# A change to a kernel

A Trainium2 kernel in Tile. Each change is traced through the code before it is run; then its result is given, and at the end why.

## The inputs

The reference program's inputs, by name, type and shape:

~~~text
x: float32 [4, 512, 512]
ctx_1024: float32 [4, 512, 256]
L0_attn_Wq: float32 [512, 512]
L0_attn_Wk: float32 [512, 512]
L0_attn_Wv: float32 [512, 512]
L0_attn_Wo: float32 [512, 512]
L0_attn_splat_positions: float32 [16, 8, 32]
L0_attn_splat_directions: float32 [16, 8, 32]
L0_attn_splat_log_scales: float32 [16, 8]
L0_attn_splat_log_amplitudes: float32 [16, 8]
L0_attn_directional_strength: float32 []
L0_attn_gsa_strength: float32 []
L0_xattn_in_proj_w: float32 [512, 256]
L0_xattn_conv_w: float32 [512, 4]
L0_xattn_conv_b: float32 [512]
L0_xattn_x_proj_w: float32 [48, 512]
L0_xattn_dt_proj_w: float32 [512, 16]
L0_xattn_dt_proj_b: float32 [512]
L0_xattn_A_log: float32 [512, 16]
L0_xattn_D: float32 [512]
L0_ffn_w_gate_up: float32 [4096, 512]
L0_ffn_w_proj: float32 [512, 2048]
~~~

## The kernel

This version passes the check below. Parts that the changes do not touch are left out, as marked.

~~~python
import math
from contextlib import ExitStack
import numpy as np
import concourse.bass as bass
import concourse.tile as tile
from concourse import mybir
from concourse.masks import make_identity
from concourse._compat import with_exitstack
F32 = mybir.dt.float32
F32R = mybir.dt.float32r
BF16 = mybir.dt.bfloat16
F16 = mybir.dt.float16
I16 = mybir.dt.int16
AF = mybir.ActivationFunctionType
ALU = mybir.AluOpType
AX = mybir.AxisListType
PSUM = bass.MemoryType.PSUM
DRAM = bass.MemoryType.DRAM
B, S, HID = 4, 512, 512
NH, NS, D = 16, 8, 32
DM, DI, NST, DTR = 256, 512, 16, 16
# ... lines 22 to 27 stand in the diff
def _shape_constants():
# ... lines 29 to 38 stand in the diff
    for c in range(4):
# ... lines 40 to 49 stand in the diff
@with_exitstack
def tile_decoder_layer(
    ctx: ExitStack,
    tc: tile.TileContext,
    x: bass.AP,
# ... lines 55 to 75 left out
    wpT: bass.AP,
    cst: bass.AP,
    out: bass.AP,
):
    nc = tc.nc
# ... lines 81 to 87 stand in the diff
    nc.sync.dma_start(cs, cst)
# ... lines 89 to 105 stand in the diff
    nc.vector.memset(poshalf, 0.5)
    a_sb = const.tile([P, 4, NST], F32, name="a_sb")
    cw_sb = const.tile([P, 4, 4], F32, name="cw_sb")
# ... lines 109 to 122 stand in the diff
    nc.scalar.activation(a_sb, a_sb, AF.Exp)
    nc.vector.tensor_scalar(a_sb, a_sb, -1.0, None, ALU.mult)
    da = [const.tile([P, 2, S], F32, name=f"da{i}") for i in range(3)]
    for t in da:
        nc.gpsimd.memset(t[:, :, 0:1], 0.0)
# ... lines 128 to 137 stand in the diff
    def mamba_prep(b):
        ct = mpool.tile([P, 2, S], F32, tag="ct", name=f"ct{b}")
# ... lines 140 to 146 stand in the diff
                )
            ue = u[:, eb, :]
            nc.scalar.activation(
                ue, ps, AF.Identity, bias=cb_sb[:, eb : eb + 1], scale=cw_sb[:, eb, 3:4]
            )
            for t in (2, 1, 0):
                sh = 3 - t
                nc.vector.scalar_tensor_tensor(
                    ue[:, sh:], ps[:, : S - sh], cw_sb[:, eb, t : t + 1], ue[:, sh:], ALU.mult, ALU.add
# ... lines 156 to 167 stand in the diff
        ai = mpool.tile([P, 4, S], F32, tag="dbu", bufs=3, name=f"ai{b}")
# ... lines 169 to 200 stand in the diff
        for hf in range(2):
            dat = da[(2 * (16 * b + n) + hf) % 3]
            for i in range(2):
                eb = 2 * hf + i
                nc.scalar.activation(
                    dat[:, i, 1:], delta[:, eb, 1:], AF.Exp, scale=a_sb[:, eb, n : n + 1]
                )
            hh = h[:, 2 * hf : 2 * hf + 2, :].rearrange("p k l -> p (k l)")
# ... lines 209 to 215 stand in the diff
            yield from mamba_prep(b)
            for n in range(NST):
# ... lines 218 to 237 stand in the diff
        nc.vector.tensor_tensor(m, m, s, ALU.is_gt)
        nc.vector.tensor_tensor(s, s, a, ALU.subtract)
        nc.vector.tensor_tensor(a, a, s, ALU.add)
        nc.vector.tensor_tensor(a, a, m, ALU.mult)
        nc.vector.tensor_scalar(w.bitcast(I16), w.bitcast(I16), -0x8000, None, ALU.bitwise_and)
        nc.vector.tensor_tensor(w.bitcast(I16), w.bitcast(I16), a.bitcast(I16), ALU.bitwise_or)
        nc.sync.dma_start(dst, w3)
    bones = const.tile([P, P], BF16, name="bones")
    nc.vector.memset(bones, 0.0)
    nc.vector.memset(bones[0:64, 0:64], 1.0 / 64)
    nc.vector.memset(bones[64:128, 64:128], 1.0 / 64)
    def quant_stream(qp, psf):
        for f in range(4):
            for k in range(4):
                quant_tile(
                    qp, psf, wguT[k * P : (k + 1) * P, f * 1024 : (f + 1) * 1024], guq[k][f], f"g{k}_{f}"
                )
                yield 1.0
        for f in range(8):
            quant_tile(
                qp, psf, wpT[f * 256 : (f + 1) * 256, :].rearrange("(a p) d -> p a d", p=P), wpq[f], f"p{f}"
            )
            yield 1.0
    class Stream:
        def __init__(self, gen, total):
            self.gen, self.total, self.at, self.live = gen, total, 0.0, True
        def step(self):
            try:
                self.at += next(self.gen)
            except StopIteration:
                self.live = False
                self.at = self.total
        def advance(self, frac):
            while self.live and self.at < frac * self.total:
                self.step()
        def finish(self):
            while self.live:
                self.step()
    mam = Stream(mamba_stream(), 4 * (14 + 16 * 7.0))
    actx = ExitStack()
# ... lines 278 to 294 stand in the diff
        for k in range(4):
            raw = pool.tile([P, HID], F32, tag="raw", bufs=2, name=f"w{nm}raw{k}")
            nc.sync.dma_start(raw, w_[k * P : (k + 1) * P, :])
            nc.scalar.copy(hi[:, k, :], raw)
            nc.vector.tensor_tensor(lo[:, k, :], raw, hi[:, k, :].bitcast(F32), ALU.subtract)
        return hi, lo
    def split_x(pool, b, key):
        xhi = pool.tile([P, 4, S], F32R, tag="xhi", name=f"xhi{key}{b}")
        xlo = pool.tile([P, 4, S], F32R, tag="xlo", name=f"xlo{key}{b}")
        for k in range(4):
            raw = pool.tile([P, S], F32, tag="raw", bufs=2, name=f"xraw{key}{b}_{k}")
            nc.sync.dma_start(raw, xT[k * P : (k + 1) * P, b * S : (b + 1) * S])
            nc.scalar.copy(xhi[:, k, :], raw)
            nc.vector.tensor_tensor(xlo[:, k, :], raw, xhi[:, k, :].bitcast(F32), ALU.subtract)
        return xhi, xlo
    def mm3(ps, whi, wlo, xhi, xlo, first, last):
        nc.tensor.matmul(ps, whi, xhi, start=first, stop=False)
        nc.tensor.matmul(ps, whi, xlo, start=False, stop=False)
        nc.tensor.matmul(ps, wlo, xhi, start=False, stop=last)
    p_at = 0.0
    P_TOTAL = 4 * 38 + 4 * 80 + 4 * 85.0
# ... lines 316 to 335 stand in the diff
        dn = qk.tile([P, D], F32, name="dn")
        nc.sync.dma_start(pn, pos)
        nc.sync.dma_start(dn, dirs)
        sq2 = qk.tile([P, 2], F32, name="sq2")
        t32 = qk.tile([P, D], F32, name="t32")
        for i, v_ in enumerate((pn, dn)):
            nc.vector.tensor_tensor(t32, v_, v_, ALU.mult)
            nc.vector.tensor_reduce(sq2[:, i : i + 1], t32, AX.X, ALU.add)
        nc.gpsimd.tensor_tensor(sq2, sq2, poshalf, ALU.pow)
# ... lines 345 to 352 left out
        nc.vector.tensor_tensor(t32, pn, dn, ALU.mult)
        nc.vector.tensor_reduce(npd, t32, AX.X, ALU.add)
        nc.vector.tensor_scalar(npd, npd, -1.0, None, ALU.mult)
        nc.vector.tensor_scalar(pn, pn, -2.0, None, ALU.mult)
        pmT = qk.tile([P, P], F32, name="pmT")
        dmT = qk.tile([P, P], F32, name="dmT")
        ex = qk.tile([P, 4, D], F32, name="ex")
        for v_, dst in ((pn, pmT), (dn, dmT)):
# ... lines 361 to 367 stand in the diff
        nc.sync.dma_start(nis, lsc)
        nc.scalar.activation(nis, nis, AF.Exp)
        nc.vector.tensor_scalar(nis, nis, 0.3, 1.2, ALU.max, ALU.min)
        nc.vector.tensor_tensor(nis, nis, nis, ALU.mult)
        nc.vector.reciprocal(nis, nis)
        nc.vector.tensor_scalar(nis, nis, -0.5, None, ALU.mult)
        la = qk.tile([NH, NS], F32, name="la")
# ... lines 375 to 382 left out
        lad = dram.tile([P, 1], F32, name="lad")
        nc.sync.dma_start(lad.rearrange("(h n) o -> h (n o)", h=NH), la)
        amp = qk.tile([P, 1], F32, name="amp")
        nc.sync.dma_start(amp, lad)
        sg = qk.tile([P, 2], F32, name="sg")
        nc.sync.dma_start(sg[:, 0:1], bc(dstr, [P, 1]))
        nc.sync.dma_start(sg[:, 1:2], bc(gstr, [P, 1]))
        nc.scalar.activation(sg, sg, AF.Exp, scale=-1.0)
# ... lines 391 to 403 stand in the diff
        nc.vector.tensor_scalar(s1k, dsc, -1.0, 1.0, ALU.mult, ALU.add)
        nc.vector.tensor_tensor(s1q, s1k, amp, ALU.mult)
# ... lines 406 to 413 stand in the diff
            for c in range(4):
                r = slice(32 * c, 32 * c + 32)
                nc.tensor.matmul(tp[r, :], onesbd, sq[:, c, :], start=False, stop=True, skip_group_check=True)
            for c in range(4):
                r = slice(32 * c, 32 * c + 32)
                nc.tensor.matmul(pj[r, :], dmT[:, r], q32[:, c, :], start=True, stop=True, skip_group_check=True)
            d2 = qk.tile([P, S], F32, tag="d2", name=f"d2{nm}{b}")
            pp = qk.tile([P, S], F32, tag="pp", name=f"pp{nm}{b}")
# ... lines 422 to 428 left out
            dst = qan[b] if nm == "q" else qk.tile([P, S], F32, tag="ka", name=f"ka{b}")
            nc.vector.scalar_tensor_tensor(dst, pp, s2, d2, ALU.mult, ALU.add)
            return dst
        def qkv_stream():
            for b in range(B):
                xhi, xlo = split_x(qk, b, "q")
                yield 0.5
                ka = None
                for nm in ("q", "k"):
                    whi, wlo = whl[nm]
# ... lines 439 to 464 stand in the diff
                        ka = affinity(b, "k", q32, sq, s1k, dsc)
# ... lines 466 to 502 stand in the diff
            follow()
    with tc.tile_pool(name="att", bufs=1) as at:
        wo_sb = at.tile([P, 4, HID], F32, name="wo_sb")
        nc.sync.dma_start(wo_sb, wo.rearrange("(k p) h -> p k h", p=P))
        QS = [at.tile([97, 4, S], F32R, name=f"QS{i}") for i in range(2)]
        KS = [at.tile([97, 4, S], F32R, name=f"KS{i}") for i in range(2)]
        one_f = at.tile([97, S], F32, name="one_f")
# ... lines 510 to 514 left out
        dens = {}
        avs = {}
        def load_group(g):
            b, c = divmod(g, 4)
            nc.gpsimd.dma_start(QS[g % 2][0:96], qst[b][c].rearrange("h r f -> r h f"))
            nc.gpsimd.dma_start(KS[g % 2][0:96], kst[b][c].rearrange("h r f -> r h f"))
            vt = at.tile([P, 4, P], F32, tag="vt", bufs=2, name=f"vt{g}")
            nc.sync.dma_start(vt, vd[b][:, :, c * P : (c + 1) * P].rearrange("t p h -> p t h"))
# ... lines 523 to 538 stand in the diff
            nc.gpsimd.dma_start(
                QS[g % 2][96:97].rearrange("o h f -> o (h f)"), mrow
# ... lines 541 to 554 stand in the diff
            if kb == 0:
                avs[g] = ps_a(f"av{g}")
                if c == 0:
                    dens[b] = ps_d(f"den{b}")
            for h in range(4):
                r = slice(32 * h, 32 * h + 32)
                nc.tensor.matmul(
                    avs[g][r, :], vts[g][:, kb, r], pt[:, h, :], start=(kb == 0), stop=(kb == 3), skip_group_check=True
                )
            for h in range(4):
                r = slice(32 * h, 32 * h + 32)
                nc.tensor.matmul(
                    dens[b][r, :], onesel[:, c, :], pt[:, h, :],
                    start=(kb == 0 and c == 0), stop=(kb == 3 and c == 3), skip_group_check=True,
                )
        def att_stream():
            load_group(0)
            mx = at.tile([P, 16], F32, tag="mx", bufs=2, name="mx0")
            for h in range(4):
                score_head(0, h, mx)
            max_row(0, mx)
# ... lines 576 to 585 stand in the diff
                prev = None
                for kb in range(4):
                    pt = unit_scores(g, kb)
                    if prev is not None:
                        unit_values(g, *prev)
                    prev = (kb, pt)
                    if nx and kb < 2:
                        score_head(g + 1, 2 * kb, mx)
                        score_head(g + 1, 2 * kb + 1, mx)
# ... lines 595 to 640 stand in the diff
        quant.finish()
    actx.close()
    fp = ctx.enter_context(tc.tile_pool(name="ffn", bufs=1))
    fps = ctx.enter_context(tc.tile_pool(name="fps", bufs=1, space=PSUM))
    def ps_f(name, shape=(P, 512)):
        return fps.tile(list(shape), F32, tag="f", bufs=3, name=name)
    wgu = fp.tile([P, 4, 2 * FH], BF16, name="wgu")
# ... lines 648 to 688 stand in the diff
                tt = slice(t * P, (t + 1) * P)
# ... lines 690 to 695 stand in the diff
                nc.gpsimd.dma_start(wpt, wpq[j // 2])
            gps, ups = ps_f(f"g{b}_{j}"), ps_f(f"u{b}_{j}")
            for ps, c0 in ((gps, j * P), (ups, FH + j * P)):
                for k in range(4):
                    w_ = wgu[:, k, c0 : c0 + P]
                    nc.tensor.matmul(ps, w_, hi[:, k, :], start=(k == 0), stop=False)
                    nc.tensor.matmul(ps, w_, lo[:, k, :], start=False, stop=(k == 3))
            if pend is not None:
                proj(*pend)
# ... lines 705 to 729 stand in the diff
            nc.vector.scalar_tensor_tensor(y, acc[t], inv[:, t : t + 1], y, ALU.mult, ALU.add)
            layer_norm(fp, y, y, f"3_{b}_{t}")
            nc.sync.dma_start(out[b * S + t * P : b * S + (t + 1) * P, :], y)
        yield 2.0
# ... lines 734 to 756 stand in the diff
    "xT": lambda i: i["x"].reshape(B * S, HID).T,
    "ctxT": lambda i: i["ctx_1024"].transpose(0, 2, 1),
    "wq": lambda i: i["L0_attn_Wq"],
    "wk": lambda i: i["L0_attn_Wk"],
    "wv": lambda i: i["L0_attn_Wv"],
    "wo": lambda i: i["L0_attn_Wo"],
    "pos": lambda i: i["L0_attn_splat_positions"].reshape(P, D),
    "dirs": lambda i: i["L0_attn_splat_directions"].reshape(P, D),
# ... lines 765 to 780 left out
def kernel(**inputs):
# ... lines 782 to 786 left out
    for name, lay in _LAYOUT.items():
        a = np.ascontiguousarray(lay(raw))
        arrays[f"in_{name}_dram"] = a
        args.append(
            nc.dram_tensor(f"in_{name}_dram", a.shape, mybir.dt.from_np(a.dtype), kind="ExternalInput").ap()
        )
    args.append(nc.dram_tensor("out_0_dram", (B * S, HID), F32, kind="ExternalOutput").ap())
# ... lines 794 to 797 left out
~~~

## The check

Each version is built for the chip and then run in the instruction-level simulator with its race detector on. The run must end, and the outputs must be finite and agree with the reference within bounds. A version can fail by a data race, a semaphore race, a deadlock, NaN or inf, wrong values, a read of memory that it has not written, or a refusal by the build. The simulator fills memory that was never written with NaN and refuses most reads of bytes that still belong to an earlier tile. Tile gives a tile its slot at its first write; tiles of one tag take their slots in the order in which the code first writes them, while other ready work may be reordered; a deadlock over slots is found when the kernel is built.

## Change 1, to the kernel above

~~~diff
--- before.py
+++ after.py
@@ -22,6 +22,7 @@
 FH = 2048
 P = 128
 XS = 2048.0
+HS = 0.5 / (XS * XS)
 LN_EPS = 1e-5
 RMS_EPS = float(np.finfo(np.float32).eps)
 SM = 1.0 / math.sqrt(D)
@@ -29,10 +30,6 @@
     r = np.arange(P)
     rc, rj = r // 32, (r // 8) % 4
     m4 = (rj[:, None] == np.arange(4)[None, :]).astype(np.float32)
-    selc = np.zeros((P, 4, P), np.float32)
-    for c in range(4):
-        for j in range(4):
-            selc[32 * j + c, c, 32 * j : 32 * j + 32] = 1.0
     dmap = np.zeros((P, P), np.float32)
     dmap[r, 32 * rj + rc] = 1.0
     onesel = np.zeros((P, 4, 32), np.float32)
@@ -40,10 +37,9 @@
         onesel[:, c, c] = 1.0
     onesel[:, 0, 4:] = 1.0
     onesbd = (r[:, None] // 32 == np.arange(32)[None, :] // 8).astype(np.float32)
+    quad = (r[:, None] % 32 == 0).astype(np.float32)
     return np.ascontiguousarray(
-        np.concatenate(
-            [m4, selc.reshape(P, -1), dmap, dmap.T, onesel.reshape(P, -1), onesbd], axis=1
-        )
+        np.concatenate([m4, dmap, onesel.reshape(P, -1), onesbd, quad], axis=1)
     )
 def bc(ap, shape):
     return ap.to_broadcast(shape)
@@ -81,7 +77,7 @@
     const = ctx.enter_context(tc.tile_pool(name="const", bufs=1))
     dram = ctx.enter_context(tc.tile_pool(name="dram", bufs=1, space=DRAM))
     mpool = ctx.enter_context(tc.tile_pool(name="mam", bufs=1))
-    mps = ctx.enter_context(tc.tile_pool(name="mps", bufs=1, space=PSUM))
+    psum = {}
     ident = const.tile([P, P], F32, name="ident")
     make_identity(nc, ident)
     cs = const.tile([P, cst.shape[1]], F32, name="cs")
@@ -89,17 +85,15 @@
     o = 0
     m4 = cs[:, o : o + 4]
     o += 4
-    selc0 = cs[:, o : o + 512]
-    o += 512
     dmap = cs[:, o : o + P]
-    o += P
-    sel20 = cs[:, o : o + P]
     o += P
     onesel = cs[:, o : o + P].rearrange("p (c m) -> p c m", c=4)
     o += P
     onesbd = cs[:, o : o + 32]
-    ones1 = const.tile([P, 1], F32, name="ones1")
-    nc.vector.memset(ones1, 1.0)
+    o += 32
+    quad = cs[:, o : o + 1]
+    ones32 = const.tile([P, 32], F32, name="ones32")
+    nc.vector.memset(ones32, 1.0)
     neghalf = const.tile([P, 4], F32, name="neghalf")
     nc.vector.memset(neghalf, -0.5)
     poshalf = const.tile([P, 2], F32, name="poshalf")
@@ -109,14 +103,24 @@
     cb_sb = const.tile([P, 4], F32, name="cb_sb")
     dtb_sb = const.tile([P, 4], F32, name="dtb_sb")
     dsk_sb = const.tile([P, 4], F32, name="dsk_sb")
-    xp_sb = const.tile([P, 4, 48], F32, name="xp_sb")
-    dt_sb = const.tile([DTR, DI], F32, name="dt_sb")
+    xp_sb = const.tile([P, 4, P], F32, name="xp_sb")
+    dt_sb = const.tile([80, DI], F32R, name="dt_sb")
     inp_sb = const.tile([P, 2, DI], F32, name="inp_sb")
     nc.sync.dma_start(inp_sb, inpT.rearrange("(k p) e -> p k e", p=P))
     nc.sync.dma_start(cw_sb, cw.rearrange("(k p) t -> p k t", p=P))
     nc.sync.dma_start(cb_sb, cb.rearrange("(k p) o -> p (k o)", p=P))
-    nc.sync.dma_start(xp_sb, xpT.rearrange("(k p) m -> p k m", p=P))
-    nc.sync.dma_start(dt_sb, dtT)
+    nc.gpsimd.memset(xp_sb, 0.0)
+    xpv = xpT.rearrange("(k p) m -> p k m", p=P)
+    for r_ in range(3):
+        nc.sync.dma_start(xp_sb[:, :, 32 * r_ : 32 * r_ + DTR], xpv[:, :, :DTR])
+    nc.sync.dma_start(xp_sb[:, :, 96:], xpv[:, :, DTR:])
+    with tc.tile_pool(name="dtset", bufs=1) as dtp:
+        dtr = dtp.tile([80, DI], F32, name="dtr")
+        nc.gpsimd.memset(dtr, 0.0)
+        for r_ in range(3):
+            nc.sync.dma_start(dtr[32 * r_ : 32 * r_ + DTR, :], dtT)
+        nc.scalar.copy(dt_sb, dtr)
+        nc.vector.tensor_tensor(dt_sb[64:80, :], dtr[64:80, :], dt_sb[64:80, :].bitcast(F32), ALU.subtract)
     nc.sync.dma_start(dtb_sb, dtb.rearrange("(k p) o -> p (k o)", p=P))
     nc.sync.dma_start(dsk_sb, dskip.rearrange("(k p) o -> p (k o)", p=P))
     nc.sync.dma_start(a_sb, alog.rearrange("(k p) n -> p k n", p=P))
@@ -128,10 +132,16 @@
     qst = [[dram.tile([4, 96, S], F32, name=f"qst{b}_{c}") for c in range(4)] for b in range(B)]
     kst = [[dram.tile([4, 96, S], F32, name=f"kst{b}_{c}") for c in range(4)] for b in range(B)]
     vd = [dram.tile([4, P, HID], F32, name=f"vd{b}") for b in range(B)]
-    xdd = [dram.tile([48, S], F32, name=f"xdd{b}") for b in range(B)]
+    xdd = [dram.tile([32, S], F32, name=f"xdd{b}") for b in range(B)]
     accd = [dram.tile([4, P, S], F32, name=f"accd{b}") for b in range(B)]
     x1d = [dram.tile([4, P, HID], F32, name=f"x1d{b}") for b in range(B)]
     x2d = [dram.tile([4, P, HID], F32, name=f"x2d{b}") for b in range(B)]
+    x2hd = [dram.tile([P, 4, S], F16, name=f"x2hd{b}") for b in range(B)]
+    x2ld = [dram.tile([P, 4, S], F16, name=f"x2ld{b}") for b in range(B)]
+    d1d = [dram.tile([P, S], F32, name=f"d1d{b}") for b in range(B)]
+    d2d = [dram.tile([P, S], F32, name=f"d2d{b}") for b in range(B)]
+    r1d = [dram.tile([4, 4, S], F32, name=f"r1d{b}") for b in range(B)]
+    r2d = [dram.tile([4, 4, S], F32, name=f"r2d{b}") for b in range(B)]
     guq = [[dram.tile([P, 1024], BF16, name=f"guq{k}_{f}") for f in range(4)] for k in range(4)]
     wpq = [dram.tile([P, 2, 512], BF16, name=f"wpq{f}") for f in range(8)]
     mst = {}
@@ -140,7 +150,7 @@
         nc.sync.dma_start(ct, ctxT[b].rearrange("(k p) l -> p k l", p=P))
         u = mpool.tile([P, 4, S], F32, tag="u", name=f"u{b}")
         for eb in range(4):
-            ps = mps.tile([P, S], F32, tag="m", name=f"xin{b}_{eb}")
+            ps = psum["m"](f"xin{b}_{eb}")
             for k in range(2):
                 nc.tensor.matmul(
                     ps, inp_sb[:, k, eb * P : (eb + 1) * P], ct[:, k, :], start=(k == 0), stop=(k == 1)
@@ -156,12 +166,15 @@
                 )
             yield 2.0
         nc.scalar.activation(u, u, AF.Silu)
-        xps = mps.tile([48, S], F32, tag="m", name=f"xps{b}")
+        xps = psum["m"](f"xps{b}")
         for eb in range(4):
             nc.tensor.matmul(xps, xp_sb[:, eb, :], u[:, eb, :], start=(eb == 0), stop=(eb == 3))
-        xd = mpool.tile([48, S], F32, tag="xd", name=f"xd{b}")
-        nc.scalar.copy(xd, xps)
-        nc.sync.dma_start(xdd[b], xd)
+        xd = mpool.tile([80, S], F32R, tag="xd", name=f"xd{b}")
+        nc.scalar.copy(xd, xps[0:80, :])
+        nc.vector.tensor_tensor(xd[32:48, :], xps[32:48, :], xd[32:48, :].bitcast(F32), ALU.subtract)
+        xbc = mpool.tile([P, S], F32, tag="e", bufs=2, name=f"xbc{b}")
+        nc.scalar.copy(xbc[96:, :], xps[96:, :])
+        nc.sync.dma_start(xdd[b], xbc[96:, :])
         yield 2.0
         delta = mpool.tile([P, 4, S], F32, tag="delta", name=f"delta{b}")
         du = mpool.tile([P, 4, S], F32, tag="du", name=f"du{b}")
@@ -169,32 +182,29 @@
         for eb in range(4):
             nc.scalar.activation(ai[:, eb, :], u[:, eb, :], AF.Copy, scale=dsk_sb[:, eb : eb + 1])
         nc.sync.dma_start(accd[b].rearrange("k p l -> p k l"), ai)
-        es, ms = [], []
         for eb in range(4):
-            ps = mps.tile([P, S], F32, tag="m", name=f"dps{b}_{eb}")
-            nc.tensor.matmul(ps, dt_sb[:, eb * P : (eb + 1) * P], xd[0:DTR, :], start=True, stop=True)
+            ps = psum["m"](f"dps{b}_{eb}")
+            nc.tensor.matmul(ps, dt_sb[:, eb * P : (eb + 1) * P], xd, start=True, stop=True)
             e = mpool.tile([P, S], F32, tag="e", bufs=2, name=f"e{b}_{eb}")
-            m = mpool.tile([P, S], F32, tag="mx", bufs=2, name=f"m{b}_{eb}")
             db = dtb_sb[:, eb : eb + 1]
+            m, w = du[:, eb, :], delta[:, eb, :]
             nc.scalar.activation(e, ps, AF.Abs, bias=db)
             nc.vector.tensor_scalar(m, ps, db, 0.0, ALU.add, ALU.max)
             nc.scalar.activation(e, e, AF.Exp, scale=-1.0)
-            de = delta[:, eb, :]
-            nc.vector.tensor_scalar(de, e, 1.0, None, ALU.add)
-            nc.vector.scalar_tensor_tensor(e, de, 1.0, e, ALU.subtract, ALU.subtract)
+            nc.vector.tensor_scalar(w, e, 1.0, None, ALU.add)
+            nc.vector.scalar_tensor_tensor(e, w, 1.0, e, ALU.subtract, ALU.subtract)
             nc.gpsimd.tensor_tensor(m, m, e, ALU.subtract)
-            es.append(e)
-            ms.append(m)
-            nc.scalar.activation(de, de, AF.Ln)
-            nc.gpsimd.tensor_tensor(de, de, m, ALU.add)
-            nc.vector.tensor_tensor(du[:, eb, :], de, u[:, eb, :], ALU.mult)
             yield 2.0
+        nc.scalar.activation(delta, delta, AF.Ln)
+        nc.gpsimd.tensor_tensor(delta, delta, du, ALU.add)
+        nc.vector.tensor_tensor(du, delta, u, ALU.mult)
+        yield 2.0
         mst[b] = (delta, du)
     def mamba_step(b, n):
         delta, du = mst[b]
         bct = mpool.tile([P, 2, S], F32, tag="bc", bufs=2, name=f"bc{b}_{n}")
         nc.sync.dma_start(
-            bct, bc(xdd[b][DTR + n : 48 : NST, :].unsqueeze(0), [P, 2, S])
+            bct, bc(xdd[b][n:32:NST, :].unsqueeze(0), [P, 2, S])
         )
         h = mpool.tile([P, 4, S], F32, tag="dbu", bufs=3, name=f"h{b}_{n}")
         nc.gpsimd.tensor_tensor(h, du, bc(bct[:, 0:1, :], [P, 4, S]), ALU.mult)
@@ -209,7 +219,8 @@
             nc.vector.tensor_tensor_scan(
                 hh, dat.rearrange("p k l -> p (k l)"), hh, 0.0, ALU.mult, ALU.add
             )
-        nc.vector.tensor_tensor(h, h, bc(bct[:, 1:2, :], [P, 4, S]), ALU.mult)
+            hc = h[:, 2 * hf : 2 * hf + 2, :]
+            nc.vector.tensor_tensor(hc, hc, bc(bct[:, 1:2, :], [P, 2, S]), ALU.mult)
         nc.gpsimd.dma_start(accd[b].rearrange("k p l -> p k l"), h, accum_op=ALU.add)
     def mamba_stream():
         for b in range(B):
@@ -218,20 +229,60 @@
                 mamba_step(b, n)
                 yield 7.0
             mdone.add(b)
-    mdone = set()
+    mdone, xdone, gdone = set(), set(), set()
+    def layer_norm(pool, dst, src, key):
+        st = pool.tile([P, 6], F32, tag="lnst", bufs=2, name=f"lnst{key}")
+        mv = pool.tile([P, 2], F32, tag="lnmv", bufs=2, name=f"lnmv{key}")
+        rs = pool.tile([P, 1], F32, tag="lnrs", bufs=2, name=f"lnrs{key}")
+        nc.vector.bn_stats(st, src)
+        nc.vector.bn_aggr(mv, st)
+        nc.vector.tensor_scalar(rs, mv[:, 1:2], LN_EPS, None, ALU.add)
+        nc.gpsimd.tensor_tensor(rs, rs, neghalf[:, 0:1], ALU.pow)
+        nc.vector.tensor_scalar(dst, src, mv[:, 0:1], rs, ALU.subtract, ALU.mult)
+    def gate(b):
+        yg = mpool.tile([P, 4, S], F32, tag="dbu", bufs=3, name=f"yg{b}")
+        nc.sync.dma_start(yg, accd[b].rearrange("k p l -> p k l"))
+        z = mpool.tile([P, 4, S], F32, tag="u", name=f"z{b}")
+        nc.sync.dma_start(z, x1d[b].rearrange("k p l -> p k l"))
+        nc.scalar.activation(z, z, AF.Silu)
+        nc.gpsimd.tensor_tensor(yg, yg, z, ALU.mult)
+        for lb in range(4):
+            ll = slice(lb * P, (lb + 1) * P)
+            ps = psum["m"](f"yT{b}_{lb}")
+            for eb in range(4):
+                nc.tensor.transpose(ps[:, eb * P : (eb + 1) * P], yg[:, eb, ll], ident)
+            x2 = mpool.tile([P, HID], F32, tag="x2", bufs=2, name=f"x2_{b}_{lb}")
+            nc.sync.dma_start(x2, x1d[b][lb])
+            nc.vector.tensor_tensor(x2, x2, ps, ALU.add)
+            layer_norm(mpool, x2, x2, f"2_{b}_{lb}")
+            nc.sync.dma_start(x2d[b][lb], x2)
+            pt = psum["m"](f"x2T{b}_{lb}")
+            for k in range(4):
+                nc.tensor.transpose(pt[:, k * P : (k + 1) * P], x2[:, k * P : (k + 1) * P], ident)
+            pv = pt.rearrange("p (k l) -> p k l", k=4)
+            hi = mpool.tile([P, 4, P], F16, tag="x2hi", name=f"x2hi{b}_{lb}")
+            lo = mpool.tile([P, 4, P], F16, tag="x2lo", name=f"x2lo{b}_{lb}")
+            nc.scalar.activation(hi, pv, AF.Copy, scale=XS)
+            nc.vector.scalar_tensor_tensor(lo, pv, XS, hi, ALU.mult, ALU.subtract)
+            nc.sync.dma_start(x2hd[b][:, :, ll], hi)
+            nc.sync.dma_start(x2ld[b][:, :, ll], lo)
+        gdone.add(b)
+    def gate_ready():
+        for b in range(B):
+            if b in mdone and b in xdone and b not in gdone:
+                gate(b)
     def quant_tile(qp, psf, src, dst, key):
         w = qp.tile([P, 1024], BF16, tag="qw", bufs=1, name=f"qw{key}")
         w3 = w if len(src.shape) == 2 else w.rearrange("p (a b) -> p a b", a=src.shape[1])
         nc.gpsimd.dma_start(w3, src)
         a = qp.tile([P, 1024], BF16, tag="qa", name=f"qa{key}")
-        nc.vector.tensor_scalar(a.bitcast(I16), w.bitcast(I16), 0x7FFF, None, ALU.bitwise_and)
-        ps = psf(f"qps{key}")
+        nc.scalar.activation(a, w, AF.Abs)
+        s = qp.tile([P, 1024], BF16, tag="qs", name=f"qs{key}")
         for i in range(2):
-            nc.tensor.matmul(
-                ps[:, i, :], bones, a[:, i * 512 : (i + 1) * 512], start=True, stop=True
-            )
-        s = qp.tile([P, 1024], BF16, tag="qs", name=f"qs{key}")
-        nc.scalar.copy(s.rearrange("p (a b) -> p a b", a=2), ps)
+            ps = psf(f"qps{key}_{i}")
+            cc = slice(i * 512, (i + 1) * 512)
+            nc.tensor.matmul(ps, bones, a[:, cc], start=True, stop=True)
+            nc.scalar.copy(s[:, cc], ps)
         nc.vector.tensor_scalar(s, s, 1e-8, None, ALU.max)
         m = qp.tile([P, 1024], BF16, tag="qm", name=f"qm{key}")
         nc.vector.tensor_scalar(m, a, 2.0, None, ALU.mult)
@@ -278,17 +329,17 @@
     apool = actx.enter_context(tc.tile_pool(name="attk", bufs=1))
     qan = [apool.tile([P, S], F32, name=f"qan{b}") for b in range(B)]
     kvm = [apool.tile([P, P], F32, name=f"kvm{b}") for b in range(B)]
-    selc = apool.tile([P, 4, P], F32, name="selc")
-    sel2 = apool.tile([P, P], F32, name="sel2")
+    blend = apool.tile([P, 2], F32, name="blend")
     qpool = actx.enter_context(tc.tile_pool(name="qnt", bufs=1))
     aps = actx.enter_context(tc.tile_pool(name="aps", bufs=1, space=PSUM))
-    def ps_s(name):
-        return aps.tile([P, 2, 512], F32, tag="s", bufs=2, name=name)
-    def ps_a(name, shape=(P, 512)):
-        return aps.tile(list(shape), F32, tag="av", bufs=2, name=name)
-    def ps_d(name, shape=(P, 512)):
-        return aps.tile(list(shape), F32, tag="den", bufs=1, name=name)
-    quant = Stream(quant_stream(qpool, ps_s), 24.0)
+    def ps_b(name, shape=(P, 512)):
+        return aps.tile(list(shape), F32, tag="b", bufs=5, name=name)
+    def ps_a(name):
+        return aps.tile([P, 512], F32, tag="av", name=name)
+    def ps_d(name):
+        return aps.tile([P, 512], F32, tag="den", name=name)
+    psum["m"] = lambda name: aps.tile([P, 512], F32, tag="m", name=name)
+    quant = Stream(quant_stream(qpool, ps_b), 24.0)
     def split_weight(pool, nm, w_):
         hi = pool.tile([P, 4, HID], F32R, name=f"w{nm}hi")
         lo = pool.tile([P, 4, HID], F32R, name=f"w{nm}lo")
@@ -316,20 +367,33 @@
     def follow():
         mam.advance(max(0.0, (p_at + 30.0) / (P_TOTAL - 60.0)))
         quant.advance(min(1.0, p_at / 380.0))
+        gate_ready()
+    def inverse_rows(pool, den, scratch, dst, eps, scale, key):
+        ds_ = pool.tile([P, S], F32, tag="dsb", name=f"dsb{key}")
+        nc.scalar.copy(ds_, den)
+        nc.sync.dma_start(scratch, ds_)
+        q_ = pool.tile([P, 64], F32, tag="dq", name=f"dq{key}")
+        nc.sync.dma_start(
+            q_, scratch.rearrange("(j r) (k f) -> j r k f", j=4, f=64)[:, 0:4]
+        )
+        if eps:
+            nc.vector.tensor_scalar(q_, q_, eps, None, ALU.add)
+        nc.vector.reciprocal(q_, q_)
+        nc.vector.tensor_scalar(q_, q_, scale, None, ALU.mult)
+        nc.sync.dma_start(dst.rearrange("j c (k f) -> j c k f", f=64), q_)
     with tc.tile_pool(name="vproj", bufs=1) as vp:
         vhi, vlo = split_weight(vp, "v", wv)
         for b in range(B):
             xhi, xlo = split_x(vp, b, "v")
-            for tp_ in range(2):
-                ps = ps_s(f"vps{b}_{tp_}")
-                for i in range(2):
-                    tt = slice((2 * tp_ + i) * P, (2 * tp_ + i + 1) * P)
-                    for k in range(4):
-                        mm3(ps[:, i, :], xhi[:, k, tt], xlo[:, k, tt], vhi[:, k, :], vlo[:, k, :], k == 0, k == 3)
-                v32 = vp.tile([P, 2, HID], F32, tag="v32", bufs=2, name=f"v32_{b}_{tp_}")
+            for t in range(4):
+                ps = ps_b(f"vps{b}_{t}")
+                tt = slice(t * P, (t + 1) * P)
+                for k in range(4):
+                    mm3(ps, xhi[:, k, tt], xlo[:, k, tt], vhi[:, k, :], vlo[:, k, :], k == 0, k == 3)
+                v32 = vp.tile([P, HID], F32, tag="v32", bufs=3, name=f"v32_{b}_{t}")
                 nc.scalar.copy(v32, ps)
-                nc.sync.dma_start(vd[b][2 * tp_ : 2 * tp_ + 2].rearrange("t p h -> p t h"), v32)
-                p_at += 5.2
+                nc.sync.dma_start(vd[b][t], v32)
+                p_at += 2.6
                 follow()
     with tc.tile_pool(name="qkv", bufs=1) as qk:
         pn = qk.tile([P, D], F32, name="pn")
@@ -361,7 +425,7 @@
             nc.vector.tensor_tensor(
                 ex, bc(m4.unsqueeze(2), [P, 4, D]), bc(v_.unsqueeze(1), [P, 4, D]), ALU.mult
             )
-            pst = ps_a("exps", (P, P))
+            pst = ps_b("exps", (P, P))
             nc.tensor.transpose(pst, ex.rearrange("p a b -> p (a b)"), ident)
             nc.vector.tensor_copy(dst, pst)
         nis = qk.tile([P, 1], F32, name="nis")
@@ -391,13 +455,8 @@
         nc.vector.tensor_scalar(sg, sg, 1.0, None, ALU.add)
         nc.vector.reciprocal(sg, sg)
         dsc = sg[:, 0:1]
-        blend = qk.tile([P, 2], F32, name="blend")
         nc.vector.tensor_scalar(blend[:, 0:1], sg[:, 1:2], 0.1, 0.05, ALU.mult, ALU.min)
         nc.vector.tensor_scalar(blend[:, 1:2], blend[:, 0:1], -1.0, 1.0, ALU.mult, ALU.add)
-        nc.vector.tensor_scalar(sel2, sel20, blend[:, 0:1], None, ALU.mult)
-        nc.vector.tensor_scalar(
-            selc.rearrange("p a b -> p (a b)"), selc0, blend[:, 1:2], None, ALU.mult
-        )
         s1k = qk.tile([P, 1], F32, name="s1k")
         s1q = qk.tile([P, 1], F32, name="s1q")
         s2q = qk.tile([P, 1], F32, name="s2q")
@@ -406,8 +465,8 @@
         nc.vector.tensor_tensor(s2q, dsc, amp, ALU.mult)
         whl = {nm: split_weight(qk, nm, w_) for nm, w_ in (("q", wq), ("k", wk))}
         def affinity(b, nm, q32, sq, s1, s2):
-            tp = ps_a(f"tp{nm}{b}")
-            pj = ps_a(f"pj{nm}{b}")
+            tp = ps_b(f"tp{nm}{b}")
+            pj = ps_b(f"pj{nm}{b}")
             for c in range(4):
                 r = slice(32 * c, 32 * c + 32)
                 nc.tensor.matmul(tp[r, :], pmT[:, r], q32[:, c, :], start=True, stop=False, skip_group_check=True)
@@ -439,26 +498,21 @@
                     q32 = qk.tile([P, 4, S], F32, tag="q32", name=f"{nm}32_{b}")
                     sq = qk.tile([P, 4, S], F32, tag="sq", name=f"{nm}sq_{b}")
                     st = qst[b] if nm == "q" else kst[b]
-                    for cp in range(2):
-                        ps = ps_s(f"{nm}ps{b}_{cp}")
-                        for i in range(2):
-                            c = 2 * cp + i
-                            cc = slice(c * P, (c + 1) * P)
-                            for k in range(4):
-                                mm3(ps[:, i, :], whi[:, k, cc], wlo[:, k, cc], xhi[:, k, :], xlo[:, k, :], k == 0, k == 3)
-                        c2 = slice(2 * cp, 2 * cp + 2)
-                        nc.scalar.copy(q32[:, c2, :], ps)
-                        nc.gpsimd.tensor_tensor(sq[:, c2, :], q32[:, c2, :], q32[:, c2, :], ALU.mult)
-                        for i in range(2):
-                            hi = qk.tile([P, S], F32R, tag="hi", bufs=3, name=f"{nm}hi{b}_{cp}_{i}")
-                            lo = qk.tile([P, S], F32R, tag="lo", bufs=3, name=f"{nm}lo{b}_{cp}_{i}")
-                            nc.scalar.copy(hi, ps[:, i, :])
-                            nc.vector.tensor_tensor(lo, ps[:, i, :], hi.bitcast(F32), ALU.subtract)
-                            d_ = st[2 * cp + i]
-                            pieces = (hi, lo, hi) if nm == "q" else (hi, hi, lo)
-                            for r, pc in enumerate(pieces):
-                                nc.sync.dma_start(d_[:, 32 * r : 32 * r + 32, :], pc.bitcast(F32))
-                        yield 5.2
+                    for c in range(4):
+                        ps = ps_b(f"{nm}ps{b}_{c}")
+                        cc = slice(c * P, (c + 1) * P)
+                        for k in range(4):
+                            mm3(ps, whi[:, k, cc], wlo[:, k, cc], xhi[:, k, :], xlo[:, k, :], k == 0, k == 3)
+                        hi = qk.tile([P, S], F32R, tag="hi", bufs=3, name=f"{nm}hi{b}_{c}")
+                        lo = qk.tile([P, S], F32R, tag="lo", bufs=3, name=f"{nm}lo{b}_{c}")
+                        nc.scalar.copy(hi, ps)
+                        nc.scalar.copy(q32[:, c, :], ps)
+                        nc.scalar.activation(sq[:, c, :], ps, AF.Square)
+                        nc.vector.tensor_tensor(lo, ps, hi.bitcast(F32), ALU.subtract)
+                        pieces = (hi, lo, hi) if nm == "q" else (hi, hi, lo)
+                        for r, pc in enumerate(pieces):
+                            nc.sync.dma_start(st[c][:, 32 * r : 32 * r + 32, :], pc.bitcast(F32))
+                        yield 2.6
                     if nm == "q":
                         affinity(b, "q", q32, sq, s1q, s2q)
                     else:
@@ -466,37 +520,35 @@
                     yield 3.0
                 ksum = qk.tile([P, 1], F32, tag="ksum", name=f"ksum{b}")
                 nc.vector.tensor_reduce(ksum, ka, AX.X, ALU.add)
-                kt_ps = ps_a(f"ktps{b}")
+                kt_ps = ps_b(f"ktps{b}")
                 for t in range(4):
                     nc.tensor.transpose(kt_ps[:, t * P : (t + 1) * P], ka[:, t * P : (t + 1) * P], ident)
                 kaT = qk.tile([P, 4, P], F32, tag="kaT", name=f"kaT{b}")
                 nc.scalar.copy(kaT.rearrange("p a b -> p (a b)"), kt_ps)
-                kv = ps_d(f"kv{b}", (P, P))
+                kv = ps_b(f"kv{b}", (P, P))
                 for t in range(4):
                     v32 = qk.tile([P, HID], F32, tag="raw", bufs=2, name=f"vre{b}_{t}")
                     nc.sync.dma_start(v32, vd[b][t])
                     for c in range(4):
                         r = slice(32 * c, 32 * c + 32)
                         nc.tensor.matmul(
-                            kv[r, :], kaT[:, t, r], v32[:, c * P : (c + 1) * P],
+                            kv[:, r], v32[:, c * P : (c + 1) * P], kaT[:, t, r],
                             start=(t == 0), stop=(t == 3), skip_group_check=True,
                         )
                 nc.vector.tensor_tensor(
-                    kvm[b].rearrange("p (a d) -> p a d", a=4),
-                    kv.rearrange("p (a d) -> p a d", a=4),
-                    bc(m4.unsqueeze(2), [P, 4, D]),
+                    kvm[b].rearrange("p (c m) -> p c m", c=4),
+                    kv.rearrange("p (c m) -> p c m", c=4),
+                    bc(onesbd.unsqueeze(1), [P, 4, 32]),
                     ALU.mult,
                 )
                 kd = qk.tile([P, P], F32, tag="kd", name=f"kd{b}")
                 nc.vector.tensor_scalar(kd, dmap, ksum, None, ALU.mult)
-                dps = ps_a(f"den2_{b}")
+                dps = ps_b(f"den2_{b}")
                 nc.tensor.matmul(dps, kd, qan[b], start=True, stop=True)
-                r2 = qk.tile([P, S], F32, tag="d2", name=f"r2_{b}")
-                nc.vector.tensor_scalar(r2, dps, 1e-8, None, ALU.add)
-                nc.vector.reciprocal(r2, r2)
-                rps = ps_a(f"r2ps{b}")
-                nc.tensor.matmul(rps, sel2, r2, start=True, stop=True)
-                nc.vector.tensor_tensor(qan[b], qan[b], rps, ALU.mult)
+                inverse_rows(qk, dps, d2d[b], r2d[b], 1e-8, blend[:, 0:1], f"2_{b}")
+                rb = qk.tile([P, S], F32, tag="d2", name=f"r2b{b}")
+                nc.sync.dma_start(rb, bc(r2d[b].rearrange("j c f -> c j f").unsqueeze(2), [4, 4, NS, S]))
+                nc.gpsimd.tensor_tensor(qan[b], qan[b], rb, ALU.mult)
                 yield 2.0
         for cst_ in qkv_stream():
             p_at += cst_
@@ -523,16 +575,12 @@
             vts[g] = vt
         def score_head(g, h, mx):
             q_, k_ = QS[g % 2], KS[g % 2]
-            for hf in range(2):
-                ps = ps_s(f"sc{g}_{h}_{hf}")
-                for i in range(2):
-                    qb = 2 * hf + i
-                    nc.tensor.matmul(
-                        ps[:, i, :], q_[0:96, h, qb * P : (qb + 1) * P], k_[0:96, h, :], start=True, stop=True
-                    )
-                nc.vector.tensor_reduce(mx[:, 4 * h + 2 * hf : 4 * h + 2 * hf + 2], ps, AX.X, ALU.max)
+            for qb in range(4):
+                ps = ps_b(f"sc{g}_{h}_{qb}")
+                nc.tensor.matmul(ps, q_[0:96, h, qb * P : (qb + 1) * P], k_[0:96, h, :], start=True, stop=True)
+                nc.vector.tensor_reduce(mx[:, 4 * h + qb : 4 * h + qb + 1], ps, AX.X, ALU.max)
         def max_row(g, mx):
-            mps_ = ps_a(f"mxT{g}", (16, P))
+            mps_ = ps_b(f"mxT{g}", (16, P))
             nc.tensor.transpose(mps_, mx, ident)
             mrow = at.tile([16, P], F32R, tag="mrow", bufs=2, name=f"mrow{g}")
             nc.scalar.activation(mrow, mps_, AF.Copy, scale=-1.0)
@@ -541,14 +589,12 @@
             )
         def unit_scores(g, kb):
             pt = at.tile([P, 4, S], F32, tag="pt", bufs=2, name=f"pt{g}_{kb}")
-            for hp in range(2):
-                ps = ps_s(f"st{g}_{kb}_{hp}")
-                for i in range(2):
-                    h = 2 * hp + i
-                    nc.tensor.matmul(
-                        ps[:, i, :], KS[g % 2][:, h, kb * P : (kb + 1) * P], QS[g % 2][:, h, :], start=True, stop=True
-                    )
-                nc.scalar.activation(pt[:, 2 * hp : 2 * hp + 2, :], ps, AF.Exp, scale=SM)
+            for h in range(4):
+                ps = ps_b(f"st{g}_{kb}_{h}")
+                nc.tensor.matmul(
+                    ps, KS[g % 2][:, h, kb * P : (kb + 1) * P], QS[g % 2][:, h, :], start=True, stop=True
+                )
+                nc.scalar.activation(pt[:, h, :], ps, AF.Exp, scale=SM)
             return pt
         def unit_values(g, kb, pt):
             b, c = divmod(g, 4)
@@ -576,10 +622,11 @@
             yield 4.0
             load_group(1)
             ao = None
+            tail = None
             for g in range(16):
                 b, c = divmod(g, 4)
                 if c == 0:
-                    ao = at.tile([P, 4, S], F32, tag="ao", name=f"ao{b}")
+                    ao = at.tile([P, 4, S], F32, tag="ao", bufs=2, name=f"ao{b}")
                 nx = g + 1 < 16
                 if nx:
                     mx = at.tile([P, 16], F32, tag="mx", bufs=2, name=f"mx{g + 1}")
@@ -595,46 +642,45 @@
                     if nx and kb == 2:
                         max_row(g + 1, mx)
                     yield 3.8
+                    if tail is not None:
+                        yield next(tail, 0.0)
                 unit_values(g, *prev)
                 if g + 2 < 16:
                     load_group(g + 2)
                 nc.scalar.copy(ao[:, c, :], avs[g])
                 if c == 3:
-                    yield from att_out(b, ao)
+                    tail = att_out(b, ao)
+                    yield next(tail)
+            for c_ in tail:
+                yield c_
         def att_out(b, ao):
-            r1 = at.tile([P, S], F32, tag="r1", name=f"r1_{b}")
-            nc.vector.reciprocal(r1, dens[b])
+            inverse_rows(at, dens[b], d1d[b], r1d[b], 0.0, blend[:, 1:2], f"1_{b}")
+            kw_ps = ps_b(f"kw{b}")
             for c in range(4):
-                rp = ps_a(f"rp{b}_{c}")
-                nc.tensor.matmul(rp, selc[:, c, :], r1, start=True, stop=True)
-                nc.vector.tensor_tensor(ao[:, c, :], ao[:, c, :], rp, ALU.mult)
-                np_ = ps_a(f"gs{b}_{c}")
-                nc.tensor.matmul(
-                    np_, kvm[b][32 * c : 32 * c + 32, :], qan[b][32 * c : 32 * c + 32, :], start=True, stop=True
-                )
-                nc.vector.tensor_tensor(ao[:, c, :], ao[:, c, :], np_, ALU.add)
-            yield 7.0
+                r = slice(32 * c, 32 * c + 32)
+                nc.tensor.matmul(kw_ps[r, :], kvm[b][:, r], wo_sb[:, c, :], start=True, stop=True)
+            kw = at.tile([P, HID], F32, tag="kw", name=f"kw{b}")
+            nc.scalar.copy(kw, kw_ps)
+            for c in range(4):
+                rb = at.tile([P, S], F32, tag="rb", bufs=2, name=f"rb{b}_{c}")
+                nc.sync.dma_start(rb, bc(r1d[b][:, c, :].unsqueeze(1), [4, 32, S]))
+                nc.vector.tensor_tensor(ao[:, c, :], ao[:, c, :], rb, ALU.mult)
+            yield 1.0
+            yield 0.0
             for t in range(4):
-                wps = ps_a(f"wo{b}_{t}")
+                wps = ps_b(f"wo{b}_{t}")
+                tt = slice(t * P, (t + 1) * P)
+                nc.tensor.matmul(wps, qan[b][:, tt], kw, start=True, stop=False)
                 for c in range(4):
-                    nc.tensor.matmul(
-                        wps, ao[:, c, t * P : (t + 1) * P], wo_sb[:, c, :], start=(c == 0), stop=(c == 3)
-                    )
+                    nc.tensor.matmul(wps, ao[:, c, tt], wo_sb[:, c, :], start=False, stop=(c == 3))
                 xr = at.tile([P, HID], F32, tag="xr", bufs=2, name=f"xr{b}_{t}")
                 nc.sync.dma_start(xr, x[b * S + t * P : b * S + (t + 1) * P, :])
                 nc.vector.tensor_tensor(xr, xr, wps, ALU.add)
                 layer_norm(at, xr, xr, f"1_{b}_{t}")
                 nc.sync.dma_start(x1d[b][t], xr)
-                yield 3.5
-        def layer_norm(pool, dst, src, key):
-            st = pool.tile([P, 6], F32, tag="lnst", bufs=2, name=f"lnst{key}")
-            mv = pool.tile([P, 2], F32, tag="lnmv", bufs=2, name=f"lnmv{key}")
-            rs = pool.tile([P, 1], F32, tag="lnrs", bufs=2, name=f"lnrs{key}")
-            nc.vector.bn_stats(st, src)
-            nc.vector.bn_aggr(mv, st)
-            nc.vector.tensor_scalar(rs, mv[:, 1:2], LN_EPS, None, ALU.add)
-            nc.gpsimd.tensor_tensor(rs, rs, neghalf[:, 0:1], ALU.pow)
-            nc.vector.tensor_scalar(dst, src, mv[:, 0:1], rs, ALU.subtract, ALU.mult)
+                if t == 3:
+                    xdone.add(b)
+                yield 4.3
         for cst_ in att_stream():
             p_at += cst_
             follow()
@@ -648,41 +694,14 @@
     for f in range(4):
         for k in range(4):
             nc.sync.dma_start(wgu[:, k, f * 1024 : (f + 1) * 1024], guq[k][f])
-    x2t = {}
-    def pre_stream(b):
-        yg = fp.tile([P, 4, S], F32, tag="yg", name=f"yg{b}")
-        nc.sync.dma_start(yg, accd[b].rearrange("k p l -> p k l"))
-        for eb in range(4):
-            z = fp.tile([P, S], F32, tag="z", bufs=2, name=f"z{b}_{eb}")
-            nc.sync.dma_start(z, x1d[b][eb])
-            nc.scalar.activation(z, z, AF.Silu)
-            nc.gpsimd.tensor_tensor(yg[:, eb, :], yg[:, eb, :], z, ALU.mult)
-        yield
-        hi = fp.tile([P, 4, S], F16, tag="x2hi", bufs=2, name=f"x2hi{b}")
-        lo = fp.tile([P, 4, S], F16, tag="x2lo", bufs=2, name=f"x2lo{b}")
-        for lb in range(4):
-            ll = slice(lb * P, (lb + 1) * P)
-            ps = ps_f(f"yT{b}_{lb}")
-            for eb in range(4):
-                nc.tensor.transpose(ps[:, eb * P : (eb + 1) * P], yg[:, eb, ll], ident)
-            x2 = fp.tile([P, HID], F32, tag="x2", bufs=2, name=f"x2_{b}_{lb}")
-            nc.sync.dma_start(x2, x1d[b][lb])
-            nc.vector.tensor_tensor(x2, x2, ps, ALU.add)
-            layer_norm(fp, x2, x2, f"2_{b}_{lb}")
-            nc.sync.dma_start(x2d[b][lb], x2)
-            yield
-            pt = ps_f(f"x2T{b}_{lb}")
-            for k in range(4):
-                nc.tensor.transpose(pt[:, k * P : (k + 1) * P], x2[:, k * P : (k + 1) * P], ident)
-            pv = pt.rearrange("p (k l) -> p k l", k=4)
-            nc.scalar.activation(hi[:, :, ll], pv, AF.Copy, scale=XS)
-            nc.vector.scalar_tensor_tensor(lo[:, :, ll], pv, XS, hi[:, :, ll], ALU.mult, ALU.subtract)
-            yield
-        x2t[b] = (hi, lo)
+    psum["m"] = ps_f
     def ffn_stream(b):
-        hi, lo = x2t[b]
+        hi = fp.tile([P, 4, S], F16, tag="x2h", bufs=2, name=f"xh{b}")
+        lo = fp.tile([P, 4, S], F16, tag="x2l", bufs=2, name=f"xl{b}")
+        nc.sync.dma_start(hi, x2hd[b])
+        nc.sync.dma_start(lo, x2ld[b])
         acc = [fps.tile([P, HID], F32, tag="acc", bufs=4, name=f"acc{b}_{t}") for t in range(4)]
-        h2 = fp.tile([P, S], F32, tag="h2", name=f"h2_{b}")
+        ssp = fps.tile([P, S], F32, tag="ss", name=f"ss{b}")
         wpt = None
         def proj(j, hh, hl, wp_):
             for t in range(4):
@@ -690,6 +709,7 @@
                 nc.tensor.matmul(acc[t], hh[:, tt], wp_, start=(j == 0), stop=False)
                 nc.tensor.matmul(acc[t], hl[:, tt], wp_, start=False, stop=(j == 15))
         pend = None
+        sqs = []
         for j in range(16):
             if j % 2 == 0:
                 wpt = fp.tile([P, 2, HID], F32R, tag="wp", bufs=3, name=f"wp{b}_{j}")
@@ -705,25 +725,31 @@
             h = fp.tile([P, S], F32, tag="h", bufs=2, name=f"h{b}_{j}")
             hh = fp.tile([P, S], F32R, tag="hh", bufs=2, name=f"hh{b}_{j}")
             hl = fp.tile([P, S], F32R, tag="hl", bufs=2, name=f"hl{b}_{j}")
-            nc.scalar.activation(h, gps, AF.Silu, scale=1.0 / XS)
-            nc.vector.tensor_tensor(h, h, ups, ALU.mult)
+            sq = fp.tile([P, S], F32, tag="sq", bufs=4, name=f"sq{b}_{j}")
+            nc.scalar.activation(h, gps, AF.Tanh, scale=0.5 / XS)
+            nc.vector.scalar_tensor_tensor(h, h, 1.0, gps, ALU.add, ALU.mult)
+            nc.vector.scalar_tensor_tensor(h, h, HS, ups, ALU.mult, ALU.mult)
             nc.scalar.copy(hh, h)
-            nc.vector.tensor_tensor(hl, h, hh.bitcast(F32), ALU.subtract)
-            if j == 0:
-                nc.scalar.activation(h2, h, AF.Square, scale=1.0 / XS)
-            else:
-                nc.scalar.activation(h, h, AF.Square, scale=1.0 / XS)
-                nc.gpsimd.tensor_tensor(h2, h2, h, ALU.add)
+            nc.gpsimd.tensor_tensor(hl, h, hh.bitcast(F32), ALU.subtract)
+            nc.scalar.activation(sq, h, AF.Square)
+            sqs.append(sq)
+            if j % 4 == 3:
+                for i, q_ in enumerate(sqs):
+                    nc.tensor.matmul(
+                        ssp[32 * i : 32 * i + 32, :], ones32, q_, start=(j == 3), stop=(j == 15), skip_group_check=True
+                    )
+                sqs = []
             pend = (j, hh, hl, wpt[:, j % 2, :])
             yield 5.2
         proj(*pend)
-        ss = ps_f(f"ss{b}", (P, 4))
+        sss = fp.tile([P, S], F32, tag="h", bufs=2, name=f"sss{b}")
+        nc.scalar.copy(sss, ssp)
+        sst = ps_f(f"sst{b}", (P, 4))
         for t in range(4):
-            nc.tensor.matmul(ss[:, t : t + 1], h2[:, t * P : (t + 1) * P], ones1, start=True, stop=True)
+            nc.tensor.matmul(sst[:, t : t + 1], sss[:, t * P : (t + 1) * P], quad, start=True, stop=True)
         inv = fp.tile([P, 4], F32, tag="inv", bufs=2, name=f"inv{b}")
-        nc.vector.tensor_scalar(inv, ss, 1.0 / FH, RMS_EPS, ALU.mult, ALU.add)
+        nc.vector.tensor_scalar(inv, sst, 1.0 / FH, RMS_EPS, ALU.mult, ALU.add)
         nc.gpsimd.tensor_tensor(inv, inv, neghalf, ALU.pow)
-        nc.vector.tensor_scalar(inv, inv, 1.0 / XS, None, ALU.mult)
         for t in range(4):
             y = fp.tile([P, HID], F32, tag="y", bufs=2, name=f"y{b}_{t}")
             nc.sync.dma_start(y, x2d[b][t])
@@ -734,23 +760,12 @@
     def need(b):
         while b not in mdone:
             mam.step()
-    need(0)
-    for _ in pre_stream(0):
-        pass
+        gate_ready()
     for b in range(B):
-        pre = None
-        for i, cst_ in enumerate(ffn_stream(b)):
+        need(b)
+        for cst_ in ffn_stream(b):
             p_at += cst_
-            mam.advance(max(0.0, (p_at + 30.0) / (P_TOTAL - 60.0)))
-            if b + 1 < B:
-                if i == 5:
-                    need(b + 1)
-                    pre = pre_stream(b + 1)
-                if pre is not None:
-                    next(pre, None)
-        if pre is not None:
-            for _ in pre:
-                pass
+            follow()
     mam.finish()
 _LAYOUT = {
     "x": lambda i: i["x"].reshape(B * S, HID),
~~~

### Trace

1. Hunks in order.
- Constants: HS added; `selc` and `dmap.T` dropped, `quad` added; `cs` is re-sliced.
- Pool `mps` replaced by the dict `psum`; `ones32` added.
- `xp_sb` widened to 128 columns, `dt_sb` becomes [80, DI] F32R, set through pool `dtset`.
- `xdd` shrinks to 32 rows; new DRAM tiles x2hd, x2ld, d1d, d2d, r1d, r2d.
- `mamba_prep`/`mamba_step`: PSUM from `psum["m"]`, `xd` in three strips from rows 0, 32 and 64, m and w kept in du and delta, one Ln.
- `gate` moves into `mpool` with tags "dbu", "u", "x2" and PSUM tag "m"; `gate_ready` is called from `follow` and `need`.
- `quant_tile`: one-bank PSUM tiles.
- PSUM tags in `aps`: b 5, av 1, den 1, m 1.
- `inverse_rows` through DRAM; v projection, q/k, scores per bank.
- `kv` written as `kv[:, r]`; `kvm` masked with onesbd.
- `att_out` becomes a `tail` interleaved with the next group; `ao` bufs=2.
- FFN: Tanh form, `ssp` sums, `psum["m"] = ps_f`, `pre_stream` removed.

2. Constants. Widths are m4 4, dmap 128, onesel 128, onesbd 32, quad 1. The offsets advance 4, 128, 128, 32, which lands quad on its own column. Closed.

3. Delta projection. Is the split consistent? xps rows 0-15, 32-47 and 64-79 each hold the dt part, rows 96-127 hold B and C, and the rest are zero by the memset of xp_sb. xd holds hi at 0-15, lo at 32-47, hi at 64-79. dt_sb holds hi, hi, lo. The sum is hi·hi + lo·hi + hi·lo. xdd rows n and n+16 are B and C, as `n:32:NST` takes them. Closed.

4. PSUM space. aps: 5+1+1+1 = 8 banks. fps: f 3, acc 4, ss 1 = 8. Both fit. `psum["m"]` is set before any `mam` step. Closed.

5. `inverse_rows`. The scratch row is 32j+c; `[:, 0:4]` gives (j, c, k, 64) = 128 rows of 64, and dst is r[j][c][k·64+f]. The r2 read back goes (c, j, n), which is row 32c+8j+n, the row order of qan; the r1 read back goes (j, 32), the row order of ao. A DMA whose two sides have different shapes but equal counts already stands in `mrow` to QS[96:97]. The indices agree.

6. kv. `kv[r, :]` used one quadrant per c. `kv[:, r]` writes all four quadrants and 32 columns per c, with `start=(t == 0)` for each c inside the t loop. At t=0, c=0 writes columns 0-31; c=1 with start then clears the written bits. The Trainium skill's PSUM page says a first matmul clears the whole 2 KiB bank over the quadrants it writes, so the bits of columns 0-31 go too. At t=1, c=0 without start finds clear bits and overwrites, so the t=0 part is lost for c=0, 1 and 2; c=3 was last and keeps its own. This is a finding: finite wrong values in kvm, though damped by a blend of at most 0.05.

7. Gate against mamba. Question: can `gate(b)` take tag "u" while the next batch's `u` is still needed? Both `u = mpool.tile(... tag="u" ...)` and `z = mpool.tile([P, 4, S], F32, tag="u", ...)` use a pool of bufs=1, so they share one slot. After the last `yield 7.0` of batch b, the next step runs `mdone.add(b)` and, with no yield between, enters `mamba_prep(b+1)` as far as the first `yield 2.0`: u{b+1} has its eb=0 part written, while eb=1..3 lie ahead. So a gate that waits for mdone alone starts in the middle of a prep.

8. Timing by hand. Prep costs 8+2+8+2 = 20 and the steps 112, so a batch is 132; the stream total is 504. P_TOTAL - 60 = 752, so the target of `advance` is 0.6702·(p_at+30). The v phase ends at p_at 41.6; qkv adds 4·29.3, giving 158.8; the first attention yield brings 162.8. Batch 0's heads end at 224.6. Its tail reaches t=3 after five more units: p_at 260.8, target 194.9. mam is then past 152, in batch 1's steps, so all reads of u1 are already in the code ahead of z0. gate(0) closes.

9. gate(1). Batch 1's heads end at 224.6+60.8+17.2+1 = 303.6, and tail t=3 adds xdone(1) at 339.8, target 247.8. mam is still below 264, so mdone(1) is missing. It comes when the target passes 264, at p_at about 364. Each `follow` moves the target by less than 3, so mam stops at 266 or 268, with one or two of the four eb parts of prep(2) issued. `gate_ready` then runs gate(1) right there.

10. The consequence. z1's first write is the DMA from x1d[1]; it needs the "u" slot, held by u2 until u2's last reader, `nc.vector.tensor_tensor(du, delta, u, ALU.mult)`, at the end of prep(2). That reader needs the remaining xin2, xps2 and dps2 tiles, all of tag "m" with a single buffer. Tiles of a tag are first written in code order: xin2_0 (perhaps xin2_1), then yT1_0, then the rest. yT1_0's transposes need yg, which needs z1. So z1 waits for u2's release, u2's release for later xin2 tiles, those for yT1_0, and yT1_0 for z1. Reordering cannot break it, since the tag order is fixed. The cycle is closed on every schedule.

11. Remaining places. `tail`: dens[b] is copied by `inverse_rows` in the first `next(tail)`, before the next group's den write; av is copied before its next first write; two `ao` buffers suffice since tail ends at g=5 kb=0. FFN scale: (tanh+1)·gps·HS·ups gives silu(g)·u, so dropping 1/XS from inv is right. ssp uses one quadrant per i, and quad picks one row each. Closed. SBUF totals cannot be formed from the printed lines.

12. Weighing. Two faults stand: the kv accumulation gives wrong values at run time, and the u/m slot cycle in gate(1) is met when slots are assigned at build. The second comes first and does not depend on tolerances. The forecast is a deadlock reported by the build.

Verdict before the run: it deadlocks (chance of passing: 4 in 100).

### Result

The version deadlocked.

~~~text
DeadlockException: Deadlock detected!
Tile ct3_6883 (needed by I-6884, InstDMACopy from kernel.py::150) is waiting for a slot of tag 'ct' of pool 'mam' (bufs=1); all of that tag's slots are held by ct2_4939.
Tile x2_1_2_5037 (needed by I-5038, InstDMACopy from kernel.py::255) is waiting for a slot of tag 'x2' of pool 'mam' (bufs=2); all of that tag's slots are held by x2_1_0_4981, x2_1_1_5009.
Tile z1_4972 (needed by I-4973, InstDMACopy from kernel.py::246) is waiting for a slot of tag 'u' of pool 'mam' (bufs=1); all of that tag's slots are held by u2_4941.
Tile wp0_6_6449 (needed by I-6450, InstDMACopy from kernel.py::716) is waiting for a slot of tag 'wp' of pool 'ffn' (bufs=3); all of that tag's slots are held by wp0_0_6192, wp0_2_6271, wp0_4_6362.
Tile y0_2_7053 (needed by I-7054, InstDMACopy from kernel.py::755) is waiting for a slot of tag 'y' of pool 'ffn' (bufs=2); all of that tag's slots are held by y0_0_7029, y0_1_7041.
If the tiles on a line above must be live at the same time, raise bufs= for their tag or give some of them another tag.
  line 809, in kernel: with tile.TileContext(nc) as tc:
~~~

## Why change 1 failed

Another version passed the same check. Against the failing version (the hunks that bear on the fault; 3 others are left out):

~~~diff
--- before.py
+++ after.py
@@ -227,8 +227,10 @@
             yield from mamba_prep(b)
             for n in range(NST):
                 mamba_step(b, n)
+                if n == NST - 1:
+                    mdone.add(b)
+                gate_ready()
                 yield 7.0
-            mdone.add(b)
     mdone, xdone, gdone = set(), set(), set()
     def layer_norm(pool, dst, src, key):
         st = pool.tile([P, 6], F32, tag="lnst", bufs=2, name=f"lnst{key}")
@@ -367,20 +369,18 @@
     def follow():
         mam.advance(max(0.0, (p_at + 30.0) / (P_TOTAL - 60.0)))
         quant.advance(min(1.0, p_at / 380.0))
-        gate_ready()
     def inverse_rows(pool, den, scratch, dst, eps, scale, key):
         ds_ = pool.tile([P, S], F32, tag="dsb", name=f"dsb{key}")
         nc.scalar.copy(ds_, den)
-        nc.sync.dma_start(scratch, ds_)
+        for j in range(4):
+            nc.sync.dma_start(scratch.rearrange("(c j) f -> j c f", j=4)[j], ds_[32 * j : 32 * j + 4, :])
         q_ = pool.tile([P, 64], F32, tag="dq", name=f"dq{key}")
-        nc.sync.dma_start(
-            q_, scratch.rearrange("(j r) (k f) -> j r k f", j=4, f=64)[:, 0:4]
-        )
+        nc.sync.dma_start(q_, scratch.rearrange("h (k f) -> (h k) f", f=64))
         if eps:
             nc.vector.tensor_scalar(q_, q_, eps, None, ALU.add)
         nc.vector.reciprocal(q_, q_)
         nc.vector.tensor_scalar(q_, q_, scale, None, ALU.mult)
-        nc.sync.dma_start(dst.rearrange("j c (k f) -> j c k f", f=64), q_)
+        nc.sync.dma_start(dst.rearrange("h (k f) -> (h k) f", f=64), q_)
     with tc.tile_pool(name="vproj", bufs=1) as vp:
         vhi, vlo = split_weight(vp, "v", wv)
         for b in range(B):
~~~

The message says z1 waits for the slot of tag "u", held by u2. `gate(b)` writes `z = mpool.tile([P, 4, S], F32, tag="u", ...)` in a pool with bufs=1, and `follow` calls it as soon as `mdone` and `xdone` allow. But `mdone.add(b)` runs only on the resume after the last `yield 7.0`, which goes straight on into `mamba_prep(b+1)` and stops at its first `yield 2.0`.

So gate(1) is coded after the first part of prep(2). z1 needs u2 released. u2's last reader, `nc.vector.tensor_tensor(du, delta, u, ALU.mult)`, comes after the rest of the prep. That rest needs later tiles of the single-buffer PSUM tag "m", coded behind yT1_0, whose transposes need z1. The message names the u half; the half through "m" is likely. ct3 and x2_1_2 wait behind the same jam.

The deciding rule, from the check's text, is that tiles of one tag are first written in code order. The repair adds b to `mdone` and calls `gate_ready()` after a `mamba_step`, before the yield, and drops the call in `follow`. Every reader of u and every "m" tile of the prep then precedes the gate: a cure. The earlier kernel's `pre_stream` used pool `fp` and `ps_f` instead.

On a chip. The build stops while the instructions are being ordered, so no program exists and nothing reaches a chip.

The trace in hindsight. Steps 7, 9 and 10 decided it. The recount agrees: total 504, divisor 752, xdone(1) at 339.8 with target 247.8. The follow that crosses 264 comes at p_at 366.4, target about 265.7, so mam stops at 266 with one eb part issued, within the trace's "266 or 268". The result settles step 10's u half; the "m" half stays likely. No printed hunk of the version that passed touches step 6's second fault: by the skill page on PSUM each later `start` clears the bank's bits, so the t=0 part is lost for c = 0, 1 and 2. If the three hunks left out do not touch it either, that pass shows only that the check did not fail on it. Step 11 left the SBUF total open for lack of lines.

To carry over. When a block that takes a slot from a shared single-buffer tag is moved to a callback between generator yields, find every yield at which it can fire and check that the slot's current holder has its last reader already coded, with no tile of a shared PSUM tag that this holder still needs queued behind the new block.
